# A change to a kernel

A Trainium2 kernel in raw Bass. Each change is traced through the code before it is run; then its result is given, and at the end why.

## The inputs

The reference program's inputs, by name, type and shape:

~~~text
x: float32 [2, 256, 256]
ctx_768: float32 [2, 4096, 192]
mask_BxS_bf1: bool [2, 256]
mask_BxS2_bf1: bool [2, 4096]
L0_xattn_Wq: float32 [256, 256]
L0_xattn_bq: float32 [256]
L0_xattn_Wk: float32 [192, 256]
L0_xattn_bk: float32 [256]
L0_xattn_Wv: float32 [192, 256]
L0_xattn_bv: float32 [256]
L0_xattn_Wo: float32 [256, 256]
L0_xattn_bo: float32 [256]
L0_attn_Uq: float32 [8, 32, 32]
L0_attn_Vq: float32 [8, 32, 32]
L0_attn_bq: float32 [8, 32]
L0_attn_Uk: float32 [8, 32, 32]
L0_attn_Vk: float32 [8, 32, 32]
L0_attn_bk: float32 [8, 32]
L0_attn_Uv: float32 [8, 32, 32]
L0_attn_Vv: float32 [8, 32, 32]
L0_attn_bv: float32 [8, 32]
L0_ffn_gate_w: float32 [16, 256]
L0_ffn_w1: float32 [16, 256, 128]
L0_ffn_w3: float32 [16, 256, 128]
L0_ffn_w2: float32 [16, 128, 256]
L1_xattn_Wq: float32 [256, 128]
L1_xattn_Wk: float32 [192, 128]
L1_xattn_Wv: float32 [192, 256]
L1_xattn_W_film_in: float32 [256, 512]
L1_xattn_b_film_in: float32 [512]
L1_xattn_W_film_out: float32 [256, 512]
L1_xattn_b_film_out: float32 [512]
L1_xattn_g_norm_in: float32 [256]
L1_xattn_b_norm_in: float32 [256]
L1_xattn_g_norm_out: float32 [256]
L1_xattn_b_norm_out: float32 [256]
L1_xattn_g_ffn: float32 [256]
L1_xattn_b_ffn: float32 [256]
L1_xattn_W1: float32 [256, 1024]
L1_xattn_b1: float32 [1024]
L1_xattn_W2: float32 [1024, 256]
L1_xattn_b2: float32 [256]
L1_xattn_log_dt: float32 [256]
L1_xattn_A_re: float32 [256, 64]
L1_xattn_A_im: float32 [256, 64]
L1_xattn_C_re: float32 [256, 64]
L1_xattn_C_im: float32 [256, 64]
L1_xattn_D_skip: float32 [256]
L1_xattn_mod_gate: float32 []
L1_attn_W_Q: float32 [8, 256, 32]
L1_attn_W_K: float32 [8, 256, 32]
L1_attn_W_V: float32 [8, 256, 32]
L1_attn_W_G: float32 [256, 256]
L1_attn_W_O: float32 [256, 256]
L1_attn_gn_weight: float32 [256]
L1_attn_gn_bias: float32 [256]
L1_ffn_W: float32 [32, 256, 256]
L1_ffn_b: float32 [32, 256]
L1_ffn_ids: int32 [8]
L1_ffn_weights: float32 [8]
~~~

## The kernel

This version passes the check below. Parts that the changes do not touch are left out, as marked.

~~~python
# ... lines 1 to 5 stand in the diff
F32 = mybir.dt.float32
# ... lines 7 to 12 stand in the diff
P = 128
D = 256
DC = 192
DCM = DC - P
NB = 2
S = 256
T = NB * S
NT = T // P
S2 = 4096
H0, D0 = 16, 16
BLK = 512
NBB = S2 // BLK
NBLK = NB * NBB
NH = NB * H0
NCH = S2 // P
# ... lines 28 to 31 left out
class Flag:
    def __init__(self, sem, base):
        self.sem, self.base, self.n = sem, base, 0
    def up(self, ins, by=1):
        self.n += by
        return ins.then_inc(self.sem, by)
    def at(self, n):
        return self.sem, self.base + n
class Steps:
    def __init__(self, eng, own):
        self.eng, self.own, self.last = eng, own, None
    def do(self, ins, flag=None):
        flag = flag or self.own
        flag.up(ins)
        self.last = flag
    def wait(self):
        if self.last:
            self.eng.wait_ge(*self.last.at(self.last.n))
    def then(self, ins, flag=None):
        self.do(ins, flag)
        self.wait()
def constants():
    w = 2 * np.pi * (np.arange(S)[None, :] + 0.5) * np.arange(S)[:, None] / (2 * S)
    dft = np.stack([np.cos(w), np.sin(w), np.cos(w).T / S, np.sin(w).T / S]).astype(np.float32)
    heads, width, base_len = 8, 32, 512.0
    pos = np.arange(S, dtype=np.float64)[None, :]
    base = ((np.arange(0, width, 2) + 0.4 * width) / (1.4 * width))[:, None]
    scale = base ** (pos / base_len)
    angle = pos / 10000.0 ** (np.arange(width // 2) / (width // 2))[:, None]
    gamma = 1 - np.exp(np.linspace(math.log(1 / 32), math.log(1 / 512), heads))[:, None]
    sign = np.tile([-1.0, 1.0], width // 2)[:, None]
    tabs = []
    for power in (1, -1):
        for f, s in ((np.cos, 1.0), (np.sin, sign)):
            t = np.repeat(f(angle) * scale ** power, 2, axis=0) * s
            tabs.append((t[None] * (gamma ** (power * pos))[:, None, :]).reshape(heads * width, S))
# ... lines 68 to 82 stand in the diff
        flags[-1].append(f)
        return f
    def run(*programs):
        with nc.allow_non_contiguous_dma(reason="short vectors and small transposed weights"):
            for program in programs:
                program()
    def row(name):
        return ins[name].rearrange("(a n) -> a n", a=1)
    def halves(name):
        return ins[name].rearrange("(k p) n -> p k n", p=P)
    phase_begins()
    bank = nc.alloc_psum_tensor("bank", [P, 8, 512], F32)
    ident = sb("ident", [P, P])
    identb = sb("identb", [P, P], BF16)
    ones = sb("ones", [P, 512])
    zeros = sb("zeros", [P, 512])
    x = sb("x", [P, NT, D])
    xn = sb("xn", [P, NT, D])
    xT = sb("xT", [P, 2, T])
# ... lines 102 to 104 left out
    x_in, ident_made, identb_made = flag("x_in"), flag("ident_made"), flag("identb_made")
    zeros_made, ones_made = flag("zeros_made"), flag("ones_made")
    ln_var, ln_root, ln_made = flag("ln_var"), flag("ln_root"), flag("ln_made")
    turned, xT_made = flag("turned"), flag("xT_made")
    proj_made, x_added = flag("proj_made"), flag("x_added")
    vec = Steps(dve, flag("vec"))
    gps = Steps(pool, flag("gps"))
# ... lines 112 to 120 left out
        ident_made.up(pool.affine_select(out=ident[:, :], in_=ident[:, :], compare_op=ALU.not_equal, fill=1.0,
                                         base=0, pattern=[[-1, P]], channel_multiplier=1))
    run(start_sync, start_pool, start_vector)
    def norm_vector(dst, src):
        for i in range(NT):
            vec.do(dve.bn_stats(stats[:, i, :], src[:, i, :]))
        vec.wait()
        for i in range(NT):
            vec.do(dve.bn_aggr(mv[:, i, :], stats[:, i, :]))
        vec.wait()
        ln_var.up(dve.tensor_scalar(rstd[:, :], mv[:, :, 1], EPS, None, ALU.add))
        dve.wait_ge(*ln_root.at(ln_var.n))
        vec.then(dve.reciprocal(rstd[:, :], rstd[:, :]))
        for i in range(NT):
            vec.do(dve.tensor_scalar(dst[:, i, :], src[:, i, :], mv[:, i, 0:1], rstd[:, i:i + 1],
                                     ALU.subtract, ALU.mult), ln_made)
# ... lines 137 to 139 left out
    def turn_tensor(src, banks=(0, 1)):
        for kt in range(2):
            for i in range(NT):
                t = pe.transpose(bank[:, banks[kt], i * P:(i + 1) * P], src(i, kt), ident[:, :])
            turned.up(t)
    def turn_scalar(k, banks=(0, 1)):
        for kt in range(2):
            act.wait_ge(*turned.at(2 * k + kt + 1))
            xT_made.up(act.copy(xT[:, kt, :], bank[:, banks[kt], :]))
    def project_tensor(srcT, w, bias, first_bank):
        for i in range(NT):
            for kt in range(2):
                t = pe.matmul(bank[:, first_bank + i, 0:D], srcT[:, kt, i * P:(i + 1) * P], w[:, kt, :],
                              start=(kt == 0), stop=(kt == 1 and bias is None))
            if bias is not None:
                t = pe.matmul(bank[:, first_bank + i, 0:D], ones[0:1, 0:P], bias, start=False, stop=True)
            proj_made.up(t)
    def add_vector(k, first_bank):
        for i in range(NT):
            dve.wait_ge(*proj_made.at(NT * k + i + 1))
            vec.do(dve.tensor_tensor(x[:, i, :], bank[:, first_bank + i, 0:D], x[:, i, :], ALU.add), x_added)
    def tokens_of(a):
        return lambda i, kt: a[:, i, kt * P:(kt + 1) * P]
# ... lines 163 to 170 stand in the diff
    are, aim, cre, cim = (sb(n, [P, 2, NSTATE]) for n in ("are", "aim", "cre", "cim"))
    wch = [sb(f"wch{c}", [P, 2, NSTATE]) for c in "ri"]
    wr, wi, AR_, AI_, CR_, CI_, er, ei, fr, fi, g1, g2, rabs = (sb(n, [P, W2S]) for n in (
        "wr", "wi", "A_r", "A_i", "C_r", "C_i", "er", "ei", "fr", "fi", "g1", "g2", "rabs"))
    s4_in, wch_made, s4_turned, s4T_made, rabs_made = (flag(n) for n in (
# ... lines 176 to 178 left out
    def s4_scalar():
        for tile, n in ((are, "A_re"), (aim, "A_im"), (cre, "C_re"), (cim, "C_im")):
            s4_in.up(act.dma_start(tile[:, :, :], ins["L1_xattn_" + n].rearrange("(t p) n -> p t n", p=P)), 16)
        s4_in.up(act.dma_start(ldt[:, :], ins["L1_xattn_log_dt"].rearrange("(t p) -> p t", p=P)), 16)
        act.wait_ge(*s4_turned.at(1))
        for k, dst in enumerate(s4_dst):
            s4T_made.up(act.copy(dst[:, :], bank[:, 6 + k // 4, k % 4 * P:(k % 4 + 1) * P]))
    def s4_vector():
# ... lines 187 to 189 left out
        vec.then(dve.tensor_scalar(dt_n[:, :], ldt[:, :], 1.0 / math.log(2.0), BIG, ALU.mult, ALU.add))
        vec.then(dve.tensor_scalar(dt_n[:, :], dt_n[:, :], BIG, None, ALU.subtract))
        vec.then(dve.tensor_scalar(dt_r[:, :], dt_n[:, :], -LN2_HI, None, ALU.mult))
        vec.then(dve.tensor_tensor(dt_r[:, :], ldt[:, :], dt_r[:, :], ALU.add))
        vec.then(dve.tensor_scalar(dt_p[:, :], dt_n[:, :], -(math.log(2.0) - LN2_HI), None, ALU.mult))
        vec.then(dve.tensor_tensor(dt_r[:, :], dt_r[:, :], dt_p[:, :], ALU.add))
        vec.then(dve.tensor_scalar(dt_p[:, :], dt_r[:, :], 1.0 / math.factorial(8), 1.0 / math.factorial(7),
                                   ALU.mult, ALU.add))
        for k in range(6, -1, -1):
            vec.then(dve.tensor_tensor(dt_p[:, :], dt_p[:, :], dt_r[:, :], ALU.mult))
            vec.then(dve.tensor_scalar(dt_p[:, :], dt_p[:, :], 1.0 / math.factorial(k), None, ALU.add))
        vec.then(dve.tensor_scalar(dt_i[:, :], dt_n[:, :], 127.0, 2.0 ** 23, ALU.add, ALU.mult))
        vec.then(dve.tensor_tensor(dt_p[:, :], dt_p[:, :], dt_i[:, :].bitcast(F32), ALU.mult))
        for dst, src in zip(wch, (are, aim)):
# ... lines 204 to 214 left out
        for k, src in enumerate(s4_src):
# ... lines 216 to 236 left out
    k_parts_d = nc.dram_tensor("k_parts_d", [NB * D, 3, S2], BF16).ap()
    k1_parts_d = nc.dram_tensor("k1_parts_d", [NB * P, 3, S2], BF16).ap()
    ctx_d = ins["ctx_768"].rearrange("b (n c p) d -> (b n) p c d", p=P, c=BLK // P)
    MS = ((0, 0), (1, P), (2, 2 * D))
    pad_made, wkv_in, wq_in, q_made, q_split, q_stored = (flag(n) for n in (
        "pad_made", "wkv_in", "wq_in", "q_made", "q_split", "q_stored"))
# ... lines 243 to 251 left out
    def keys_sync():
# ... lines 253 to 260 left out
        for n in range(NBLK):
# ... lines 262 to 264 left out
            for m in range(3):
                sp.wait_ge(*kl_done.at(6 * n + 2 * m + 2))
                dst, row0 = (k_parts_d, b * D + m * P) if m < 2 else (k1_parts_d, b * P)
# ... lines 268 to 274 left out
        for name, at, n in (("L0_xattn_Wk", 0, D), ("L0_xattn_Wv", D, D), ("L1_xattn_Wk", 2 * D, P)):
# ... lines 276 to 320 left out
    def keys_vector():
# ... lines 322 to 324 left out
        for mt in range(2):
            dve.wait_ge(*q_made.at(mt + 1))
            if mt:
                vec.wait()
# ... lines 329 to 385 left out
    G = S2 // BLK
# ... lines 387 to 486 left out
    def heads_tensor():
        def max_chunk(n, u):
            qt, c, i = u // 8, u % 8, n % 4
# ... lines 490 to 503 left out
        def scores(n, g):
            b0, at = 2 + 2 * (g % 2), G * n + g
# ... lines 506 to 509 left out
            for c in range(4):
                k0 = (4 * g + c) * P
# ... lines 512 to 561 left out
    def heads_scalar():
# ... lines 563 to 582 left out
        for n in range(NH):
            for g in range(G):
                if g == G - 1 and n + 1 < NH:
                    rows_copy(n + 1)
                at, b0 = G * n + g, 2 + 2 * (g % 2)
# ... lines 588 to 597 left out
    def heads_vector():
# ... lines 599 to 601 left out
        def max_rows_step(n, k):
            part = (k - 1) // 2
# ... lines 604 to 610 left out
            src = nmax if part == 0 else nres
# ... lines 612 to 653 left out
        for i in range(NT):
            b, qt = i // 2, i % 2
# ... lines 656 to 741 left out
    def low_scalar():
        def exps(i):
            act.wait_ge(*mA_made.at(i + 1))
            if i:
                act.wait_ge(*sA_turned.at(i))
            for h in range(HA):
                sA_made.up(act.activation(sA[:, h, :], bank[:, h % 4, (h // 4) * S:(h // 4 + 1) * S], ACT.Exp,
                                          bias=mA[:, h:h + 1]))
# ... lines 750 to 762 left out
    def low_vector():
# ... lines 764 to 790 left out
        vec.wait()
# ... lines 792 to 809 left out
        flag(n) for n in ("gate_in", "gw_turned", "gwT_made", "lg_made", "nm_made", "prob_made", "gu_made", "gate_done",
                          "hid_done", "y_made", "y_added"))
# ... lines 812 to 833 left out
        def up(e):
            j = e % 2
            pe.wait_ge(*w_in[e % 4].at(48 * (e // 4 + 1)))
            if e >= 2:
                pe.wait_ge(*hid_done.at(e - 1))
            for k in range(2):
                for kt in range(2):
                    t = pe.matmul(bank[:, 2 * j + k, :], w13[e % 4][:, k, kt, :], xT[:, kt, :], start=(kt == 0), stop=(kt == 1))
            gu_made.up(t)
# ... lines 843 to 868 left out
    def moe_vector():
# ... lines 870 to 881 left out
        vec.wait()
        for i in range(NT):
            vec.do(dve.max(best[:, i, :], prob[:, i, :]))
        vec.wait()
        for k in range(PAD):
            vec.do(dve.memset(best[:, :, TOP + k:TOP + k + 1], -1.0 - k))
        vec.wait()
        for i in range(NT):
            vec.do(dve.match_replace(rest[:, i, :], best[:, i, :], prob[:, i, :], 0.0))
        vec.then(dve.tensor_reduce(den[:, :], best[:, :, 0:TOP], AX.X, ALU.add))
        vec.do(dve.reciprocal(den[:, :], den[:, :]))
        vec.then(dve.tensor_tensor(weight[:, :, :], prob[:, :, 0:NE], rest[:, :, 0:NE], ALU.subtract))
        for i in range(NT):
            vec.do(dve.tensor_scalar(weight[:, i, :], weight[:, i, :], den[:, i:i + 1], None, ALU.mult))
        vec.wait()
# ... lines 897 to 902 left out
        def add(e):
# ... lines 904 to 907 left out
            for i in range(NT):
                y_added.up(dve.scalar_tensor_tensor(x[:, i, :], bank[:, 4 + 2 * j + i // 2, (i % 2) * D:(i % 2 + 1) * D],
                                                    weight[:, i, e:e + 1], x[:, i, :], ALU.mult, ALU.add))
        times_gate(0)
        for e in range(NE):
            if e + 1 < NE:
                times_gate(e + 1)
            add(e)
        dve.wait_ge(*y_added.at(NT * NE))
    run(moe_sync, moe_vector, moe_scalar, moe_tensor)
    phase_ends()
    H1, D1, KTOP = 4, 32, 32
    phase_begins()
# ... lines 921 to 937 stand in the diff
    K_made, kst_act, kst_dve, K_stored, KT_in, Kf_made, Kf_copied = (flag(n) for n in (
        "K_made", "kst_act", "kst_dve", "K_stored", "KT_in", "Kf_made", "Kf_copied"))
# ... lines 940 to 946 stand in the diff
            q1_stored.up(sp.dma_start(q1_parts_d[b * P:(b + 1) * P, :, :], q1p[:, :, b * S:(b + 1) * S]), 16)
        sp.wait_ge(*mrow_made.at(1))
        q1_stored.up(sp.dma_start(mask_d, mrow[:, :]), 16)
        sp.wait_ge(*kst_act.at(4))
        sp.wait_ge(*kst_dve.at(4))
        for q in range(4):
            for t in range(2):
                at = t * P + q * 32
                K_stored.up(sp.dma_start(K_d.rearrange("(a b) d -> b a d", b=LB)[:, :, at:at + 32],
                                         kst[32 * q:32 * q + LB, :, t, :]), 16)
# ... lines 957 to 959 left out
    def prep_tensor():
# ... lines 961 to 964 left out
        for kt in range(2):
            t = pe.matmul(bank[:, 2, :], wq1[:, kt, :], xT[:, kt, :], start=(kt == 0), stop=(kt == 1))
        q1_made.up(t)
        pe.wait_ge(*powers_made.at(1))
        for t_ in range(2):
            hs = slice(t_ * NSTATE, (t_ + 1) * NSTATE)
            for g in range(32):
                at = (t_ * 32 + g) * LA
                for c in range(2):
                    for q in range(4):
                        t = pe.matmul(bank[32 * q:32 * q + LB, 4 + at // 512, at % 512:at % 512 + LA],
# ... lines 976 to 982 stand in the diff
            for ft in range(2):
                for lt in range(2):
                    t = pe.matmul(bank[:, 4 + c, ft * D:(ft + 1) * D], tabs[:, c, lt, ft * P:(ft + 1) * P], KT[:, lt, :],
# ... lines 986 to 988 left out
    def prep_scalar():
# ... lines 990 to 993 left out
        for q in range(4):
            rows = slice(32 * q, 32 * q + LB)
            kst_act.up(act.copy(kst[rows, :, 0, :].rearrange("p a g -> p g a"), kp[rows, 0, :, :]))
        for c in range(2):
            act.wait_ge(*Kf_made.at(c + 1))
            Kf_copied.up(act.copy(Kf[:, c, :, :].rearrange("p f d -> p (f d)"), bank[:, 4 + c, :]))
    def prep_vector():
        norm_vector(xt, x)
        vec.wait()
        norm_vector(xh, xt)
        dve.wait_ge(*q1_made.at(1))
# ... lines 1005 to 1011 stand in the diff
            kst_dve.up(dve.tensor_copy(kst[rows, :, 1, :].rearrange("p a g -> p g a"), kp[rows, 1, :, :]))
# ... lines 1013 to 1273 stand in the diff
    vecs = sb("vecs", [P, 7, D])
    mgate = sb("mgate", [P, 1])
    W1 = sb("W1", [P, 2, HID])
# ... lines 1277 to 1281 left out
    Xf = sb("Xf", [P, 2, 2, NB, D])
    Yf = sb("Yf", [P, 2, 2, NB, D])
    tmpf = sb("tmpf", [P, NB, D])
# ... lines 1285 to 1290 stand in the diff
        "Xf_made", "Xf_copied", "Yf_made", "y_back", "hf_made", "ff_up", "ffh_made", "ff_down"))
    def film_sync():
        film_in.up(sp.dma_start(wv1[:, :], ins["L1_xattn_Wv"][0:P, :]), 16)
        film_in.up(sp.dma_start(wv2[:, :], ins["L1_xattn_Wv"][P:DC, :]), 16)
        film_in.up(sp.dma_start(mgate[:, :], ins["L1_xattn_mod_gate"].rearrange("(a n) -> a n", a=1).to_broadcast([P, 1])), 16)
# ... lines 1296 to 1301 stand in the diff
        ff_in.up(sp.dma_start(W2[:, :, :], halves("L1_xattn_W2")), 16)
        ff_in.up(sp.dma_start(b2[:, :], row("L1_xattn_b2")), 16)
        ff_in.up(sp.dma_start(b1[:, :], ins["L1_xattn_b1"].rearrange("(k p) -> p k", p=P)), 16)
    def film_tensor():
# ... lines 1306 to 1310 left out
        for k in range(2):
            if k:
                pe.wait_ge(*mod_copied.at(NT))
            for i in range(NT):
                for kt in range(2):
                    pe.matmul(bank[:, 4 + i, :], ctT[:, kt, i * P:(i + 1) * P], film[:, k, kt, :], start=(kt == 0), stop=False)
# ... lines 1317 to 1322 stand in the diff
                    t = pe.matmul(bank[:, c * 2 + ft, :], tabs[:, c, lt, ft * P:(ft + 1) * P], xhv[:, lt, :, :],
                                  start=(lt == 0), stop=(lt == 1))
                Xf_made.up(t)
        pe.wait_ge(*Yf_made.at(4))
        for nt in range(2):
            for k, (c, ft) in enumerate(((0, 0), (0, 1), (1, 0), (1, 1))):
                t = pe.matmul(bank[:, nt, :], tabs[:, 2 + c, ft, nt * P:(nt + 1) * P],
# ... lines 1330 to 1335 left out
        for m in range(MT):
            if m >= 2:
                pe.wait_ge(*ffh_made.at(m - 1))
            for kt in range(2):
                t = pe.matmul(bank[:, 2 + m % 2, :], W1[:, kt, m * P:(m + 1) * P], xT[:, kt, :], start=(kt == 0), stop=(kt == 1))
# ... lines 1341 to 1343 left out
        for i in range(NT):
            for m in range(MT):
                pe.matmul(bank[:, 4 + i, 0:D], ffh[:, m, i * P:(i + 1) * P], W2[:, m, :], start=(m == 0), stop=False)
            ff_down.up(pe.matmul(bank[:, 4 + i, 0:D], ones[0:1, 0:P], b2[0:1, :], start=False, stop=True))
    def film_scalar():
        for m in range(2):
            act.wait_ge(*ct_made.at(m + 1))
            ctT_made.up(act.copy(ctT[:, m, :], bank[:, m, :]))
# ... lines 1352 to 1367 left out
    def film_vector():
# ... lines 1369 to 1396 left out
        vec.wait()
# ... lines 1398 to 1405 left out
        vec.wait()
# ... lines 1407 to 1510 left out
    def ret_vector():
# ... lines 1512 to 1517 left out
        for n, c in enumerate("QK"):
            for m in range(2):
                dve.wait_ge(*rot_made.at(2 * n + m + 1))
                ctab, stab = (rtab[:, 2 * n + k, m:m + 1, :].to_broadcast([P, NB, S]) for k in range(2))
                turned_q, raw_c, raw_s, part = (a.rearrange("p (b s) -> p b s", b=NB) for a in (
# ... lines 1523 to 1628 left out
~~~

## The check

Each version is built for the chip and then run in the instruction-level simulator with its race detector on. The run must end, and the outputs must be finite and agree with the reference within bounds. A version can fail by a data race, a semaphore race, a deadlock, NaN or inf, wrong values, a read of memory that it has not written, or a refusal by the build. The simulator fills memory that was never written with NaN and refuses most reads of bytes that still belong to an earlier tile.

## Change 1, to the kernel above

~~~diff
--- before.py
+++ after.py
@@ -1,5 +1,4 @@
 import math
-from contextlib import ExitStack
 import numpy as np
 import concourse.bass as bass
 from concourse import mybir
@@ -7,6 +6,7 @@
 BF16 = mybir.dt.bfloat16
 I32 = mybir.dt.int32
 U8 = mybir.dt.uint8
+BYTES = {F32: 4, BF16: 2, I32: 4, U8: 1}
 ALU = mybir.AluOpType
 ACT = mybir.ActivationFunctionType
 AX = mybir.AxisListType
@@ -68,15 +68,21 @@
     return {"dft": dft, "rotary": np.stack(tabs).astype(np.float32)}
 def build(nc, ins, out):
     pe, act, dve, pool, sp = nc.tensor, nc.scalar, nc.vector, nc.gpsimd, nc.sync
-    scopes, flags, idle = [], [], []
+    END = nc.sbuf_usable_end // 32 * 32
+    marks, flags, idle = [], [], []
+    spot = [-(-nc.sbuf_base // 32) * 32]
     def sb(name, shape, dt=F32):
-        return scopes[-1].enter_context(nc.sbuf_tensor(name, shape, dt))
-    def phase_begins():
-        scopes.append(ExitStack())
+        size = -(-math.prod(shape[1:]) * BYTES[dt] // 32) * 32
+        spot[0] += size
+        assert spot[0] <= END, (name, spot[0] - END)
+        return nc.alloc_sbuf_tensor_at(name, shape, dt, offset=spot[0] - size)
+    def phase_begins(at=None):
+        marks.append(spot[0])
+        spot[0] = spot[0] if at is None else at
         flags.append([])
     def phase_ends():
         nc.all_engine_barrier()
-        scopes.pop().close()
+        spot[0] = marks.pop()
         idle.extend((f.sem, f.base + f.n) for f in flags.pop())
     def flag(name):
         f = Flag(*idle.pop(0)) if idle else Flag(nc.alloc_semaphore(name), 0)
@@ -163,8 +169,11 @@
     NSTATE, LA, LB = 64, 32, 8
     W2S = 2 * NSTATE
     HALVINGS = 10
+    below = spot[0]
+    spot[0] = END - 8 * 32 * (LA + LB) * 4
     Ap = [sb(f"Ap{c}", [P, 4, LA, 32]) for c in "ri"]
     Bp = [sb(f"Bp{c}", [P, 4, LB, 32]) for c in "ri"]
+    spot[0] = below
     phase_begins()
     ldt, dt_n, dt_r, dt_p = (sb(n, [P, 2]) for n in ("ldt", "dt_n", "dt_r", "dt_p"))
     dt_i = sb("dt_i", [P, 2], I32)
@@ -921,17 +930,17 @@
     xt = sb("xt", [P, NT, D])
     xh = sb("xh", [P, NT, D])
     c0T = [sb("c0T1", [P, T]), sb("c0T2", [DCM, T])]
+    Kf = sb("Kf", [P, 2, 2, D])
+    phase_begins()
     tabs = sb("tabs", [P, 4, 2, S])
     KT = sb("KT", [P, 2, D])
-    Kf = sb("Kf", [P, 2, 2, D])
-    phase_begins()
     wq1 = sb("wq1", [P, 2, P])
     m8 = sb("m8", [NB, S2], U8)
+    mrow = sb("mrow", [NB, S2], BF16)
     q1f, q1r, q1p = sb("q1f", [P, T]), sb("q1r", [P, T]), sb("q1p", [P, 3, T], BF16)
-    mrow = sb("mrow", [NB, S2], BF16)
     kst = sb("kst", [P, LA, 2, 32])
+    mask_d = nc.dram_tensor("mask_d", [NB, S2], BF16).ap()
     q1_parts_d = nc.dram_tensor("q1_parts_d", [NB * P, 3, S], BF16).ap()
-    mask_d = nc.dram_tensor("mask_d", [NB, S2], BF16).ap()
     K_d = nc.dram_tensor("K_d", [S, D], F32).ap()
     wq1_in, mask_in, tabs_in, q1_made, q1_split, q1_stored, mrow_made = (flag(n) for n in (
         "wq1_in", "mask_in", "tabs_in", "q1_made", "q1_split", "q1_stored", "mrow_made"))
@@ -940,7 +949,7 @@
     def prep_sync():
         wq1_in.up(sp.dma_start(wq1[:, :, :], halves("L1_xattn_Wq")), 16)
         mask_in.up(sp.dma_start(m8[:, :], ins["mask_BxS2_bf1"]), 16)
-        for k in range(4):
+        for k in range(2):
             tabs_in.up(sp.dma_start(tabs[:, k, :, :], ins["dft"][k].rearrange("(t p) n -> p t n", p=P)), 16)
         sp.wait_ge(*q1_split.at(1))
         for b in range(NB):
@@ -976,7 +985,7 @@
                                       Bp[c][hs, q, :, g], Ap[c][hs, q, :, g], start=(c == 0), stop=(c == 1))
         K_made.up(t)
         pe.wait_ge(*KT_in.at(16))
-        pe.wait_ge(*tabs_in.at(64))
+        pe.wait_ge(*tabs_in.at(32))
         pe.wait_ge(*kst_act.at(4))
         pe.wait_ge(*kst_dve.at(4))
         for c in range(2):
@@ -1005,7 +1014,7 @@
         vec.then(dve.tensor_scalar(q1f[:, :], bank[:, 2, :], 1.0 / math.sqrt(D1), None, ALU.mult))
         split3_vector(lambda k: q1p[:, k, :], q1f[:, :], q1r[:, :], q1_split)
         dve.wait_ge(*mask_in.at(16))
-        mrow_made.up(dve.tensor_scalar(mrow[:, :], m8[:, :], 1e30, -1e30, ALU.mult, ALU.add))
+        mrow_made.up(dve.tensor_scalar(mrow[:, :], m8[:, :], 1e18, -1e18, ALU.mult, ALU.add))
         dve.wait_ge(*K_made.at(1))
         for q in range(4):
             rows = slice(32 * q, 32 * q + LB)
@@ -1013,261 +1022,305 @@
     run(prep_sync, prep_vector, prep_scalar, prep_tensor)
     phase_ends()
     phase_begins()
-    NS1 = 3 * D1
-    NM = NB * H1
+    NTL, NGRP = NB * 2 * H1, NB * 2
     GC = 128
     NG = S2 // GC
-    HC = NCH // 2
-    NGR = NCH // 4
-    GROUPS = (((0, 0), (0, 1), (1, 0)), ((0, 2), (2, 0), (1, 1)))
-    k1s = [sb(f"k1s{g}", [NS1 + 1, S2], BF16) for g in range(2)]
-    q1s = [sb(f"q1s{g}", [NS1 + 1, S], BF16) for g in range(2)]
-    Sc = [sb(f"Sc{j}", [P, S2]) for j in range(2)]
-    Ex = [sb(f"Ex{j}", [P, S2]) for j in range(2)]
-    amean = sb("amean", [P, 2, S2])
+    HALF = S2 // 2
+    NQ = 8
+    NEX = 10
+    LOW = -3e38
+    STEEP = 2.0 ** 66
+    K1s = sb("K1s", [P, H1, S2], BF16)
+    qA = sb("qA", [P, NB * H1, S], BF16)
+    mq = sb("mq", [P, S2], BF16)
+    qB = mq[0:64, 0:NB * H1 * S].rearrange("p (m q) -> p m q", m=NB * H1)
+    total = [sb(f"total{i}", [P, S2]) for i in range(3)]
+    work = [sb(f"work{i}", [P, S2]) for i in range(3)]
+    spare = sb("spare", [P, S2])
+    below = sb("below", [P, S2], BF16)
+    onesb, minus = sb("onesb", [P, P], BF16), sb("minus", [P, P], BF16)
     cand = sb("cand", [P, NG, 8])
     cleft = sb("cleft", [P, NG * 8])
     top = [sb(f"top{j}", [P, KTOP]) for j in range(2)]
     rest8 = sb("rest8", [P, 8])
     worst, over = sb("worst", [P, 1]), sb("over", [P, 1])
     over_i = [sb(f"over_i{j}", [1, 1], I32) for j in range(2)]
-    thr = [sb(f"thr{j}", [P, 1]) for j in range(2)]
-    ntop = [sb(f"ntop{j}", [P, 1]) for j in range(2)]
+    nmt = [sb(f"nmt{j}", [P, 2]) for j in range(2)]
+    steep_thr = sb("steep_thr", [P, 2])
     etop = sb("etop", [P, KTOP])
-    ssum = [sb(f"ssum{j}", [P, 1]) for j in range(2)]
-    aT = [sb(f"aT{j}", [P, 4, P]) for j in range(2)]
-    c0 = sb("c0", [P, NT, DC])
+    ssum, lsum, ebias = (sb(n, [P, 2]) for n in ("ssum", "lsum", "ebias"))
+    cn = [sb(f"cn{j}", [P, 4, DC]) for j in range(2)]
+    aT = [xT[:, j, :].rearrange("p (c q) -> p c q", c=4) for j in range(2)]
+    c0 = xn[:, :, 0:DC]
     tm8 = sb("tm8", [P, NT], U8)
     tmask = sb("tmask", [P, NT])
     ctxn_d = ins["ctx_768"].rearrange("b (c p) d -> b p c d", p=P)
-    cn = [Sc[j][:, 0:HC * DC].rearrange("p (c d) -> p c d", c=HC) for j in range(2)]
-    NSEL, NEX = 15, 10
     flagged = dve.alloc_register("flagged")
-    pads_made, mean_zeroed, stack1_in, s_made, s_copied, sel, ex_made = (flag(n) for n in (
-        "pads_made", "mean_zeroed", "stack1_in", "s_made", "s_copied", "sel", "ex_made"))
-    flag_summed, flag_in, exact, kept, sum_made, share_made, scaled, added = (flag(n) for n in (
-        "flag_summed", "flag_in", "exact", "kept", "sum_made", "share_made", "scaled", "added"))
-    mean_turned, aT_made, c0_made, c0_copied, tm_in, c0_masked, c0_turned, c0T_made = (flag(n) for n in (
-        "mean_turned", "aT_made", "c0_made", "c0_copied", "tm_in", "c0_masked", "c0_turned", "c0T_made"))
+    k1_in = [flag(f"k1_in{h}") for h in range(H1)]
+    q1_in, mask1_in, consts_made = flag("q1_in"), flag("mask1_in"), flag("consts_made")
     cn_in = [flag(f"cn_in{j}") for j in range(2)]
+    s_made, s_taken, sel, over_made, over_summed, over_in, exact, picked = (flag(n) for n in (
+        "s_made", "s_taken", "sel", "over_made", "over_summed", "over_in", "exact", "picked"))
+    lsum_made, ebias_made, added, below_made, e_summed = (flag(n) for n in (
+        "lsum_made", "ebias_made", "added", "below_made", "e_summed"))
+    total_turned, aT_made, c0_made, c0_copied, tm_in, tmask_made, c0_masked, c0_turned, c0T_made = (flag(n) for n in (
+        "total_turned", "aT_made", "c0_made", "c0_copied", "tm_in", "tmask_made", "c0_masked", "c0_turned", "c0T_made"))
+    def home(t):
+        return total[t // H1 % 3] if t % H1 == 0 else work[(3 * (t // H1) + t % H1 - 1) % 3]
+    def nth_added(t):
+        return 3 * (t // H1) + t % H1
+    def pieces_before(s):
+        return 4 + 4 * min(s, NTL - 1) + 4 * max(0, min(s, NTL + 2) - 2)
+    def nth_piece(t, k):
+        return pieces_before(t - 1) + 4 * (3 <= t) + k if t else k
+    def nth_cut(t, k):
+        return pieces_before(t + 2) + k
+    def quads(s):
+        grp, k = (s - 6) // H1, (s - 6) % H1
+        return [(grp, n) for n in ((0, 1), (2, 3, 4), (5, 6, 7), ())[k]] if s >= 6 and grp < NGRP else []
     def best_sync():
-        def stack(m):
-            if m:
-                sp.wait_ge(*s_made.at(8 * m))
-            kd, qd = k1_parts_d[m * D1:(m + 1) * D1, :, :], q1_parts_d[m * D1:(m + 1) * D1, :, :]
-            for g in range(2):
-                for s, (kp_, qp) in enumerate(GROUPS[g]):
-                    stack1_in.up(sp.dma_start(k1s[g][s * D1:(s + 1) * D1, :], kd[:, kp_, :]), 16)
-                    stack1_in.up(sp.dma_start(q1s[g][s * D1:(s + 1) * D1, :], qd[:, qp, :]), 16)
-            stack1_in.up(sp.dma_start(k1s[0][NS1:NS1 + 1, :], mask_d[m // H1:m // H1 + 1, :]), 16)
-        def load_context(b, j):
-            sp.wait_ge(*kept.at(8 * b + 7 + j))
-            cn_in[j].up(sp.dma_start(cn[j], ctxn_d[b][:, j * HC:(j + 1) * HC, :]), 16)
-        sp.wait_ge(*pads_made.at(4))
-        stack(0)
+        def load_keys(b, h):
+            if b:
+                sp.wait_ge(*s_made.at(nth_cut(H1 + h, 3) + 1))
+            kd = k1_parts_d[b * P + h * D1:b * P + (h + 1) * D1, :, :]
+            for s, part in enumerate((0, 1, 2, 0)):
+                k1_in[h].up(sp.dma_start(K1s[s * D1:(s + 1) * D1, h, :], kd[:, part, :]), 16)
+        load_keys(0, 0)
         for b in range(NB):
-            for h in range(1, H1):
-                stack(b * H1 + h)
-            load_context(b, 0)
-            if b + 1 < NB:
-                stack((b + 1) * H1)
-            load_context(b, 1)
+            mask1_in.up(sp.dma_start(mq[64 + 32 * b:65 + 32 * b, :], mask_d[b:b + 1, :]), 16)
+        qd = q1_parts_d.rearrange("(m d) s q -> d m s q", d=D1)
+        for s, part in enumerate((0, 0, 0, 2)):
+            q1_in.up(sp.dma_start(qA[s * D1:(s + 1) * D1, :, :], qd[:, :, part, :]), 16)
+        for s in range(2):
+            q1_in.up(sp.dma_start(qB[s * D1:(s + 1) * D1, :, :], qd[:, :, 1, :]), 16)
+        for h in range(1, H1):
+            load_keys(0, h)
         tm_in.up(sp.dma_start(tm8[:, :], ins["mask_BxS_bf1"].rearrange("b (t p) -> p (b t)", p=P)), 16)
+        next_keys = {2: 0, 4: 1, 7: 2, 10: 3}
+        for at in range(NQ * NGRP):
+            if at in next_keys:
+                load_keys(1, next_keys[at])
+            if at >= 2:
+                sp.wait_ge(*c0_made.at(at - 1))
+            cn_in[at % 2].up(sp.dma_start(cn[at % 2][:, :, :], ctxn_d[at // (2 * NQ)][:, at % NQ * 4:at % NQ * 4 + 4, :]), 16)
     def best_tensor():
-        def score(r):
-            j = r % 2
-            if j == 0:
-                pe.wait_ge(*stack1_in.at(16 * 13 * (r // 2 + 1)))
+        def piece(t, k, nth, cut):
+            b, qt, h = t // 8, t // H1 % 2, t % H1
+            q = slice(qt * P, (qt + 1) * P)
+            b0, r = 2 * (nth % 3), 64 + 32 * b
+            if nth >= 3:
+                pe.wait_ge(*s_taken.at(nth - 2))
+            keys = [slice((2 * k + c) * 512, (2 * k + c + 1) * 512) for c in range(2)]
+            for c in range(2):
+                pe.matmul(bank[:, b0 + c, :], onesb[r:r + 1, :], mq[r:r + 1, keys[c]], start=True, stop=False)
+                pe.matmul(bank[:, b0 + c, :], qA[:, b * H1 + h, q], K1s[:, h, keys[c]], start=False, stop=False)
+                m = pe.matmul(bank[:, b0 + c, :], qB[:, b * H1 + h, q], K1s[0:64, h, keys[c]], start=False, stop=not cut)
+                if cut:
+                    m = pe.matmul(bank[:, b0 + c, :], minus[:, :], below[:, keys[c]], start=False, stop=True)
+            s_made.up(m)
+        def score(t, k):
+            if k == 0:
+                pe.wait_ge(*k1_in[t % H1].at(64 * (t // 8 + 1)))
+                pe.wait_ge(*mask1_in.at(32))
+            piece(t, k, nth_piece(t, k), False)
+        def cut_score(t, k):
+            if k == 0:
+                pe.wait_ge(*below_made.at(t + 1))
+            piece(t, k, nth_cut(t, k), True)
+        def sum_over(t):
+            pe.wait_ge(*over_made.at(t + 1))
+            if t:
+                pe.wait_ge(*over_in.at(t))
+            pe.wait_ge(*aT_made.at(sum(len(quads(s)) for s in range(t + 1))))
+            over_summed.up(pe.matmul(bank[0:1, 6, 0:1], over[:, :], ones[:, 0:1], start=True, stop=True))
+        def turn_quad(grp, n):
+            at = NQ * grp + n
+            pe.wait_ge(*added.at(2 * (3 * grp + 2) + 1 + n // 4))
+            if at:
+                pe.wait_ge(*aT_made.at(at))
+            pe.wait_ge(*over_in.at(min(NTL, 4 * grp + 6 + (n >= 2) + (n >= 5))))
+            for c in range(4):
+                k0 = (4 * n + c) * P
+                m = pe.transpose(bank[:, 6, c * P:(c + 1) * P], total[grp % 3][:, k0:k0 + P], ident[:, :])
+            total_turned.up(m)
+        def weigh_quad(grp, n):
+            at = NQ * grp + n
+            pe.wait_ge(*aT_made.at(at + 1))
+            pe.wait_ge(*cn_in[at % 2].at(16 * (at // 2 + 1)))
+            if n == 0 and grp >= 2:
+                pe.wait_ge(*c0_copied.at(grp - 1))
+            for c in range(4):
+                m = pe.matmul(bank[:, 7, grp % 2 * 256:grp % 2 * 256 + DC], aT[at % 2][:, c, :], cn[at % 2][:, c, :],
+                              start=(n == 0 and c == 0), stop=(n == NQ - 1 and c == 3))
+            c0_made.up(m)
+        pe.wait_ge(*consts_made.at(2))
+        pe.wait_ge(*q1_in.at(96))
+        for k in range(4):
+            score(0, k)
+        for s in range(NTL + 6):
+            if 1 <= s <= NTL:
+                sum_over(s - 1)
+            if 2 <= s < NTL + 2:
+                for k in range(4):
+                    cut_score(s - 2, k)
             for k in range(4):
-                at, b0 = 4 * r + k, 2 * (k % 2)
-                if at >= 2:
-                    pe.wait_ge(*s_copied.at(at - 1))
-                for c in range(2):
-                    k0 = (2 * k + c) * 512
-                    for g in range(2):
-                        t = pe.matmul(bank[:, b0 + c, :], q1s[g][:, j * P:(j + 1) * P], k1s[g][:, k0:k0 + 512],
-                                      start=(g == 0), stop=(g == 1))
-                s_made.up(t)
-        def sum_flags(r):
-            pe.wait_ge(*sel.at(NSEL * (r + 1)))
-            if r:
-                pe.wait_ge(*flag_in.at(r))
-            flag_summed.up(pe.matmul(bank[0:1, 6, 0:1], over[:, :], ones[:, 0:1], start=True, stop=True))
-        def turn_group(b, n):
-            qt, g = n // NGR, n % NGR
-            if n >= 2:
-                pe.wait_ge(*aT_made.at(2 * NGR * b + n - 1))
-            for c in range(4):
-                k0 = (4 * g + c) * P
-                t = pe.transpose(bank[:, n % 2, c * P:(c + 1) * P], amean[:, qt, k0:k0 + P], ident[:, :])
-            mean_turned.up(t)
-        for b in range(NB):
-            score(8 * b)
-            for r in range(8 * b, 8 * b + 8):
-                sum_flags(r)
-                if r < 8 * b + 7:
-                    score(r + 1)
-            pe.wait_ge(*added.at(8 * (b + 1)))
-            pe.wait_ge(*s_copied.at(32 * (b + 1)))
-            turn_group(b, 0)
-            for n in range(2 * NGR):
-                qt, g = n // NGR, n % NGR
-                if n + 1 < 2 * NGR:
-                    turn_group(b, n + 1)
-                pe.wait_ge(*aT_made.at(2 * NGR * b + n + 1))
-                pe.wait_ge(*cn_in[4 * g // HC].at(16 * (b + 1)))
-                for c in range(4):
-                    t = pe.matmul(bank[:, 2 + qt, 0:DC], aT[n % 2][:, c, :], cn[4 * g // HC][:, (4 * g + c) % HC, :],
-                                  start=(g == 0 and c == 0), stop=(g == NGR - 1 and c == 3))
-                c0_made.up(t)
-            pe.wait_ge(*c0_copied.at(2 * (b + 1)))
-            pe.wait_ge(*aT_made.at(2 * NGR * (b + 1)))
-        pe.wait_ge(*c0_masked.at(NT))
+                if s + 1 < NTL:
+                    score(s + 1, k)
+                if k < len(quads(s)):
+                    turn_quad(*quads(s)[k])
+                if 1 <= k <= len(quads(s)):
+                    weigh_quad(*quads(s)[k - 1])
         for k, (lo, n) in enumerate(((0, P), (P, DCM))):
             for i in range(NT):
-                t = pe.transpose(bank[0:n, 4 + k, i * P:(i + 1) * P], c0[:, i, lo:lo + n], ident[:, :])
-            c0_turned.up(t)
+                if k == 0:
+                    pe.wait_ge(*c0_masked.at(i + 1))
+                m = pe.transpose(bank[0:n, 4 + k, i * P:(i + 1) * P], c0[:, i, lo:lo + n], ident[:, :])
+            c0_turned.up(m)
     def best_scalar():
-        def copy_scores(r):
+        def copy_scores(t, k):
+            nth = nth_piece(t, k)
+            b0 = 2 * (nth % 3)
+            act.wait_ge(*s_made.at(nth + 1))
+            if t % H1 == 0 and t >= 3 * H1:
+                act.wait_ge(*total_turned.at(NQ * (t // H1 - 2)))
+            if t % H1 and nth_added(t) > 3:
+                act.wait_ge(*added.at(2 * (nth_added(t) - 3)))
+            s_taken.up(act.copy(home(t)[:, k * 1024:(k + 1) * 1024], bank[:, b0:b0 + 2, :].rearrange("p c n -> p (c n)")))
+        def mark_below(t):
+            j = t % 2
+            act.wait_ge(*picked.at(t + 1))
+            if t >= 2:
+                act.wait_ge(*ebias_made.at(t - 1))
+            e_summed.up(act.activation(etop[:, :], top[j][:, :], ACT.Exp, bias=nmt[j][:, 0:1], accum_out=ssum[:, j:j + 1]))
+            if t:
+                act.wait_ge(*s_made.at(nth_cut(t - 1, 3) + 1))
+            below_made.up(act.activation(below[:, :], home(t)[:, :], ACT.Relu, bias=steep_thr[:, j:j + 1], scale=-STEEP))
+            act.wait_ge(*e_summed.at(t + 1))
+            lsum_made.up(act.activation(lsum[:, j:j + 1], ssum[:, j:j + 1], ACT.Ln, scale=float(H1)))
+        def exps(t, k):
+            nth = nth_cut(t, k)
+            b0 = 2 * (nth % 3)
+            if k == 0:
+                act.wait_ge(*ebias_made.at(t + 1))
+            act.wait_ge(*s_made.at(nth + 1))
+            s_taken.up(act.activation(home(t)[:, k * 1024:(k + 1) * 1024], bank[:, b0:b0 + 2, :].rearrange("p c n -> p (c n)"),
+                                      ACT.Exp, bias=ebias[:, t % 2:t % 2 + 1]))
+        def copy_quad(grp, n):
+            at = NQ * grp + n
+            act.wait_ge(*total_turned.at(at + 1))
+            if at >= 2:
+                act.wait_ge(*c0_made.at(at - 1))
+            aT_made.up(act.copy(xT[:, at % 2, :], bank[:, 6, :]))
+        act.preload_act_table_set("natural_log_exp_and_others")
+        for k in range(4):
+            copy_scores(0, k)
+        for s in range(NTL + 6):
+            if 2 <= s < NTL + 2:
+                for k in range(4):
+                    exps(s - 2, k)
+            if 1 <= s <= NTL:
+                mark_below(s - 1)
             for k in range(4):
-                b0 = 2 * (k % 2)
-                act.wait_ge(*s_made.at(4 * r + k + 1))
-                if r >= 2:
-                    act.wait_ge(*kept.at(r - 1))
-                if r == 8:
-                    act.wait_ge(*c0_made.at(2 * NGR))
-                s_copied.up(act.copy(Sc[r % 2][:, k * 1024:(k + 1) * 1024],
-                                     bank[:, b0:b0 + 2, :].rearrange("p c n -> p (c n)")))
-        def exps(r):
-            act.wait_ge(*sel.at(NSEL * r + 4))
-            if r >= 2:
-                act.wait_ge(*added.at(r - 1))
-            ex_made.up(act.activation(Ex[r % 2][:, :], Sc[r % 2][:, :], ACT.Exp, bias=ntop[r % 2][:, :]))
-        def sum_best(r):
-            act.wait_ge(*exact.at(NEX * (r + 1)))
-            if r:
-                act.wait_ge(*share_made.at(2 * r))
-            sum_made.up(act.activation(etop[:, :], top[r % 2][:, :], ACT.Exp, bias=ntop[r % 2][:, :],
-                                       accum_out=ssum[r % 2][:, :]))
-        def scale(r):
-            act.wait_ge(*share_made.at(2 * (r + 1)))
-            act.wait_ge(*kept.at(r + 1))
-            scaled.up(act.activation(Ex[r % 2][:, :], Ex[r % 2][:, :], ACT.Copy, scale=ssum[r % 2][:, 0:1]))
-        for b in range(NB):
-            copy_scores(8 * b)
-            for r in range(8 * b, 8 * b + 8):
-                exps(r)
-                if r > 8 * b:
-                    sum_best(r - 1)
-                if r < 8 * b + 7:
-                    copy_scores(r + 1)
-                if r > 8 * b:
-                    scale(r - 1)
-            sum_best(8 * b + 7)
-            scale(8 * b + 7)
-            for n in range(2 * NGR):
-                act.wait_ge(*mean_turned.at(2 * NGR * b + n + 1))
-                if n >= 2:
-                    act.wait_ge(*c0_made.at(2 * NGR * b + n - 1))
-                aT_made.up(act.copy(aT[n % 2][:, :, :].rearrange("p c q -> p (c q)"), bank[:, n % 2, :]))
+                if s + 1 < NTL:
+                    copy_scores(s + 1, k)
+                if k < len(quads(s)):
+                    copy_quad(*quads(s)[k])
         for k, n in enumerate((P, DCM)):
             act.wait_ge(*c0_turned.at(k + 1))
             c0T_made.up(act.copy(c0T[k][:, :], bank[0:n, 4 + k, :]))
     def best_vector():
-        def take8(n, k, dst, src, left, count, per, done):
-            dve.wait_ge(*count.at(per * n + done))
-            count.up(dve.max(dst, src))
-            dve.wait_ge(*count.at(per * n + done + 1))
-            count.up(dve.match_replace(left, dst, src, -3e38))
-        def select(r):
-            j = r % 2
-            if r:
-                dve.wait_ge(*sel.at(NSEL * r))
-            if r >= 2:
-                dve.wait_ge(*share_made.at(2 * (r - 1)))
-            for k in range(4):
-                dve.wait_ge(*s_copied.at(4 * r + k + 1))
-                for g in range(NG // 4 * k, NG // 4 * (k + 1)):
-                    t = dve.max(cand[:, g, :], Sc[j][:, g * GC:(g + 1) * GC])
-            sel.up(t)
-            take8(r, 0, top[j][:, 0:8], cand[:, :, :].rearrange("p g k -> p (g k)"), cleft[:, :], sel, NSEL, 1)
-            sel.up(dve.tensor_scalar(ntop[j][:, :], top[j][:, 0:1], -1.0, None, ALU.mult))
-        def select_rest(r):
-            j = r % 2
+        def candidates(t, k):
+            dve.wait_ge(*s_taken.at(nth_piece(t, k) + 1))
+            for g in range(8 * k, 8 * k + 8):
+                m = dve.max(cand[:, g, :], home(t)[:, g * GC:(g + 1) * GC])
+            sel.up(m)
+        def take8(dst, src, left, done):
+            dve.wait_ge(*done.at(done.n))
+            done.up(dve.max(dst, src))
+            dve.wait_ge(*done.at(done.n))
+            done.up(dve.match_replace(left, dst, src, LOW))
+        def rounds(t):
+            j = t % 2
+            if t >= 2:
+                dve.wait_ge(*lsum_made.at(t - 1))
+            take8(top[j][:, 0:8], cand[:, :, :].rearrange("p g k -> p (g k)"), cleft[:, :], sel)
             for k in range(1, KTOP // 8):
-                take8(r, k, top[j][:, 8 * k:8 * k + 8], cleft[:, :], cleft[:, :], sel, NSEL, 2 * k + 2)
-            sel.up(dve.tensor_reduce(worst[:, :], cand[:, :, 7], AX.X, ALU.max))
-            dve.wait_ge(*sel.at(NSEL * r + 11))
+                take8(top[j][:, 8 * k:8 * k + 8], cleft[:, :], cleft[:, :], sel)
+            dve.tensor_reduce(worst[:, :], cand[:, :, 7], AX.X, ALU.max)
+            dve.wait_ge(*sel.at(sel.n))
             sel.up(dve.max(rest8[:, :], cleft[:, :]))
-            sel.up(dve.tensor_copy(thr[j][:, :], top[j][:, KTOP - 1:KTOP]))
-            dve.wait_ge(*sel.at(NSEL * r + 13))
-            sel.up(dve.tensor_tensor(worst[:, :], worst[:, :], rest8[:, 0:1], ALU.max))
-            dve.wait_ge(*sel.at(NSEL * r + 14))
-            sel.up(dve.tensor_scalar(over[:, :], worst[:, :], thr[j][:, 0:1], None, ALU.is_ge))
-        def flags_to_sbuf(r):
-            dve.wait_ge(*flag_summed.at(r + 1))
-            flag_in.up(dve.tensor_copy(over_i[r % 2][:, :], bank[0:1, 6, 0:1]))
-        def keep_best(r):
-            j = r % 2
-            dve.wait_ge(*flag_in.at(r + 1))
-            dve.wait_ge(*ex_made.at(r + 1))
+            dve.wait_ge(*sel.at(sel.n))
+            over_made.up(dve.tensor_scalar(over[:, :], worst[:, :], rest8[:, 0:1], top[j][:, KTOP - 1:KTOP], ALU.max, ALU.is_ge))
+        def over_to_sbuf(t):
+            dve.wait_ge(*over_summed.at(t + 1))
+            over_in.up(dve.tensor_copy(over_i[t % 2][:, :], bank[0:1, 6, 0:1]))
+        def settle(t):
+            j = t % 2
+            dve.wait_ge(*over_in.at(t + 1))
             dve.reg_load(flagged, over_i[j][0:1, 0:1])
             with dve.If_ne(flagged, 0):
-                for k in range(KTOP // 8):
-                    take8(r, k, top[j][:, 8 * k:8 * k + 8], Sc[j][:, :], Sc[j][:, :], exact, NEX, 2 * k)
-                dve.wait_ge(*exact.at(NEX * r + 8))
-                exact.up(dve.tensor_scalar(Sc[j][:, :], Sc[j][:, :], -3e38, 2.0, ALU.is_equal, ALU.mult))
-                exact.up(dve.memset(thr[j][:, :], 1.0))
+                take8(top[j][:, 0:8], home(t)[:, :], spare[:, :], exact)
+                for k in range(1, KTOP // 8):
+                    take8(top[j][:, 8 * k:8 * k + 8], spare[:, :], spare[:, :], exact)
+                dve.wait_ge(*exact.at(NEX * t + 8))
+                exact.up(dve.tensor_scalar(spare[:, :], spare[:, :], LOW, -1e18, ALU.not_equal, ALU.mult))
+                dve.wait_ge(*exact.at(NEX * t + 9))
+                exact.up(dve.tensor_tensor(home(t)[:, :], home(t)[:, :], spare[:, :], ALU.add))
             with dve.If_eq(flagged, 0):
                 dve.sem_inc(exact.sem, NEX)
-            dve.wait_ge(*exact.at(NEX * (r + 1)))
-            kept.up(dve.scalar_tensor_tensor(Ex[j][:, :], Sc[j][:, :], thr[j][:, 0:1], Ex[j][:, :], ALU.is_ge, ALU.mult))
-        def share(r):
-            j = r % 2
-            dve.wait_ge(*sum_made.at(r + 1))
-            share_made.up(dve.tensor_scalar(ssum[j][:, :], ssum[j][:, :], float(H1), None, ALU.mult))
-            dve.wait_ge(*share_made.at(2 * r + 1))
-            share_made.up(dve.reciprocal(ssum[j][:, :], ssum[j][:, :]))
-        for g in range(2):
-            pads_made.up(dve.memset(q1s[g][NS1:NS1 + 1, :], 1.0 if g == 0 else 0.0))
-            pads_made.up(dve.memset(k1s[g][NS1:NS1 + 1, :], 0.0))
-        for b in range(NB):
-            for r in range(8 * b, 8 * b + 8):
-                select(r)
-                if r > 8 * b:
-                    keep_best(r - 1)
-                select_rest(r)
-                if r > 8 * b:
-                    share(r - 1)
-                flags_to_sbuf(r)
-            keep_best(8 * b + 7)
-            share(8 * b + 7)
-            for qt in range(2):
-                dve.wait_ge(*c0_made.at(2 * NGR * b + NGR * (qt + 1)))
-                c0_copied.up(dve.tensor_copy(c0[:, b * 2 + qt, :], bank[:, 2 + qt, 0:DC]))
+            dve.wait_ge(*exact.at(NEX * (t + 1)))
+            dve.tensor_scalar(nmt[j][:, :], top[j][:, 0:KTOP:KTOP - 1], -1.0, None, ALU.mult)
+            picked.up(dve.tensor_scalar(steep_thr[:, j:j + 1], top[j][:, KTOP - 1:KTOP], STEEP, None, ALU.mult))
+        def exp_bias(t):
+            j = t % 2
+            dve.wait_ge(*lsum_made.at(t + 1))
+            if t >= 2:
+                dve.wait_ge(*s_taken.at(nth_cut(t - 2, 3) + 1))
+            ebias_made.up(dve.tensor_scalar(ebias[:, j:j + 1], nmt[j][:, 0:1], nmt[j][:, 1:2], lsum[:, j:j + 1],
+                                            ALU.subtract, ALU.subtract))
+        def copy_c0(grp):
+            dve.wait_ge(*c0_made.at(NQ * (grp + 1)))
+            if grp == 0:
+                dve.wait_ge(*tmask_made.at(1))
+            c0_copied.up(dve.tensor_copy(c0[:, grp, :], bank[:, 7, grp % 2 * 256:grp % 2 * 256 + DC]))
+            dve.wait_ge(*c0_copied.at(grp + 1))
+            c0_masked.up(dve.tensor_scalar(c0[:, grp, :], c0[:, grp, :], tmask[:, grp:grp + 1], None, ALU.mult))
+        consts_made.up(dve.memset(onesb[:, :], 1.0))
+        consts_made.up(dve.tensor_scalar(minus[:, :], identb[:, :], -1.0, None, ALU.mult))
         dve.wait_ge(*tm_in.at(16))
-        vec.do(dve.tensor_copy(tmask[:, :], tm8[:, :]))
-        vec.wait()
-        dve.wait_ge(*c0_copied.at(NT))
-        for i in range(NT):
-            c0_masked.up(dve.tensor_scalar(c0[:, i, :], c0[:, i, :], tmask[:, i:i + 1], None, ALU.mult))
+        tmask_made.up(dve.tensor_copy(tmask[:, :], tm8[:, :]))
+        for s in range(NTL + 6):
+            for k in range(4):
+                if s < NTL:
+                    candidates(s, k)
+                if k == 0 and 1 <= s <= NTL:
+                    over_to_sbuf(s - 1)
+                if k == 1 and 1 <= s <= NTL:
+                    settle(s - 1)
+                if k == 3 and 1 <= s <= NTL:
+                    exp_bias(s - 1)
+            if s < NTL:
+                rounds(s)
+            if s >= 9 and (s - 9) % H1 == 0:
+                copy_c0((s - 9) // H1)
     def best_pool():
-        for b in range(NB):
-            if b:
-                pool.wait_ge(*mean_turned.at(2 * NGR * b))
-            mean_zeroed.up(pool.memset(amean[:, :, :], 0.0))
-            pool.wait_ge(*mean_zeroed.at(b + 1))
-            for r in range(8 * b, 8 * b + 8):
-                pool.wait_ge(*scaled.at(r + 1))
-                if r:
-                    pool.wait_ge(*added.at(r))
-                added.up(pool.tensor_tensor(amean[:, r % 2, :], amean[:, r % 2, :], Ex[r % 2][:, :], ALU.add))
+        for t in range(NTL):
+            if t % H1 == 0:
+                continue
+            for half in range(2):
+                part = slice(half * HALF, (half + 1) * HALF)
+                pool.wait_ge(*s_taken.at(nth_cut(t, 2 * half + 1) + 1))
+                if added.n:
+                    pool.wait_ge(*added.at(added.n))
+                acc = total[t // H1 % 3]
+                added.up(pool.tensor_tensor(acc[:, part], acc[:, part], home(t)[:, part], ALU.add))
     run(best_sync, best_pool, best_vector, best_scalar, best_tensor)
     phase_ends()
     HID = 4 * D
     MT = HID // P
     NAMES = ("g_norm_in", "b_norm_in", "g_norm_out", "b_norm_out", "g_ffn", "b_ffn", "D_skip")
     phase_begins()
+    tabs = sb("film_tabs", [P, 4, 2, S])
     wv1, wv2 = sb("wv1", [P, D]), sb("wv2", [DCM, D])
     film = sb("film", [P, 2, 2, 2 * D])
     bfilm = sb("bfilm", [1, 2, 2 * D])
@@ -1285,6 +1338,7 @@
     xt2 = sb("xt2", [P, NT, D])
     ffh = sb("ffh", [P, MT, T])
     VEC = {n: vecs[:, k, :] for k, n in enumerate(NAMES)}
+    film_tabs_in = flag("film_tabs_in")
     film_in, vecs_in, ff_in, ct_made, ctT_made, mod_made, mod_copied, xh_made = (flag(n) for n in (
         "film_in", "vecs_in", "ff_in", "ct_made", "ctT_made", "mod_made", "mod_copied", "xh_made"))
     Xf_made, Xf_copied, Yf_made, y_back, hf_made, ff_up, ffh_made, ff_down = (flag(n) for n in (
@@ -1296,6 +1350,8 @@
         for k, n in enumerate(("in", "out")):
             film_in.up(sp.dma_start(film[:, k, :, :], halves("L1_xattn_W_film_" + n)), 16)
             film_in.up(sp.dma_start(bfilm[:, k, :], row("L1_xattn_b_film_" + n)), 16)
+        for k in range(4):
+            film_tabs_in.up(sp.dma_start(tabs[:, k, :, :], ins["dft"][k].rearrange("(t p) n -> p t n", p=P)), 16)
         for k, n in enumerate(NAMES):
             vecs_in.up(sp.dma_start(vecs[:, k, :], row("L1_xattn_" + n).to_broadcast([P, D])), 16)
         ff_in.up(sp.dma_start(W1[:, :, :], halves("L1_xattn_W1")), 16)
@@ -1317,6 +1373,7 @@
                 mod_made.up(pe.matmul(bank[:, 4 + i, :], ones[0:1, 0:P], bfilm[0:1, k, :], start=False, stop=True))
         xhv = xh[:, :, :].rearrange("p (b t) d -> p t b d", b=NB)
         pe.wait_ge(*xh_made.at(1))
+        pe.wait_ge(*film_tabs_in.at(64))
         for c in range(2):
             for ft in range(2):
                 for lt in range(2):
~~~

### Trace

**Step 1. The diff by hunk.**
- Imports: `ExitStack` goes, `BYTES` comes.
- Allocator: `sb` places tiles at `spot[0]`; `phase_begins` and `phase_ends` push and pop it.
- `Ap`, `Bp`: pinned at `END - 40960`.
- Prep: `Kf` stays in the outer phase, `tabs` and `KT` move to the inner; two `tabs` loads, wait 32; mask 1e30 becomes 1e18.
- Best phase: rewritten. Score pieces use banks 0 to 5, bank 6 serves flags and transposes, bank 7 `c0`; new `total`, `work`, `below`; `aT` lies in `xT`, `c0` in `xn`.
- Film: own `tabs`, flag `film_tabs_in`, wait 64.

**Step 2. Can a phase overwrite `Ap`?** Ap takes 2 x 16384 and Bp 2 x 4096, together 40960, equal to 8*32*40*4. Formerly these lay beneath the phases that followed, so each unchanged phase fitted in the space less 40960. It therefore ends below the pinned range. The best phase may reach there, but the last printed reads are in `prep_tensor`, before the barrier.

**Step 3. Space of the best phase.** K1s 32768, qA 4096, mq 8192, total and work 49152 each, spare 16384, below 8192, onesb and minus 512, cand and cleft 2048, cn 6144, the small tiles 800: 177440. Beneath lie 17152 (ident to xT), xt, xh, c0T and Kf 16384, and the norm tiles. That gives 210976 plus lines 102 to 104, which are left out. The Trainium skill's SBUF page puts about 208 KiB (212992) as usable per partition. It fits if those lines hold only the small norm tiles.

**Step 4. Prep and film tables.** Prep reads `tabs[:, c, ...]` with c in 0, 1, and two loads give 32. Film loads four and waits 64 before its first printed read. `run` executes each program before `tabs` is rebound, and `spot[0] = below` runs before `below` is rebound.

**Step 5. Score operands.** Key parts (0,1,2,0) meet query parts (0,0,0,2), and qB adds part 1 against key parts 0 and 1: the same six products. Mask rows sit at 64 and 96, beside `onesb[r:r+1, :]`, and qB occupies `mq[0:64]`. The one-row matmul has `start=True` with M = 128, so all four quadrants are cleared. Does a row tile run beside another in one bank? The 128-row matmul follows it there and shares its rows; the next one-row matmul, after the 64-row one, goes to `b0 + 1`.

**Step 6. Piece numbers.** PE issues score(0), then per stage cut(s-2) and score(s+1). Score(1) begins at 4; score(3), at stage 2, at `pieces_before(2)+4` = 16; cut(0) at 12. Last, cut(15) begins at `pieces_before(17)` = 4+60+60 = 124. ACT takes them in the same order, and `s_taken.at(nth - 2)` frees the bank pair of piece nth-3.

**Step 7. Deadlock?** At stage s, `sum_over(s-1)` needs `rounds(s-1)`, which DVE issued at stage s-1. DVE `settle(s-1)` needs that sum, ACT `mark_below(s-1)` needs `picked` and cut(s-2), and cut(s-2) needs `below_made` from the stage before. Every arrow goes to work already issued. Key reload of head 0 at `at == 2` waits for cut(4) at stage 6; score(8) at stage 7 needs it. Head 3 at `at == 10` waits cut(7) at stage 9, needed at stage 10. No cycle appears.

**Step 8. Buffer reuse.** Tile 5 reuses tile 1's work slot: `nth_added` 4 waits `added.at(2)`. Tile 12 reuses total[0] after `total_turned.at(8)`, group 0 complete. `top`, `nmt` and `steep_thr` are rewritten after `lsum_made.at(t - 1)`; `ebias` after the previous exps of its column. Pool's halves wait for pieces 1 and 3 of the cut.

**Step 9. Bank 6 and bank 7.** In bank 6, transposes wait `over_in` and `aT_made`, and flag sums wait earlier quads' copies. In bank 7, does `weigh_quad(grp, 0)` wait for the copy of the other half? For grp 1, `over_in.at(10)` comes after `copy_c0(0)` on DVE's FIFO; grp 2 has `over_in.at(14)` likewise. For grp 3 the wait is capped at 16, issued in stage 16, while `copy_c0(2)` is in stage 17, and `c0_copied.at(2)` covers only groups 0 and 1. So matmuls into columns 256 up are not ordered after DVE's read of columns 0 to 191 in that bank. The PSUM page of the Trainium skill makes bank x quadrant the unit of collision. The copy needs only `c0_made.at(24)` and DVE's place in line; the matmul additionally follows cut(15), its exps, Pool's first-half addition and a transpose. The bytes are disjoint and overlap in time looks unlikely, so this is possible, not certain.

**Step 10. The cutoff.** `below = Relu(-STEEP*s + STEEP*thr)` is 0 for kept scores. A masked score gives 1e18 * 7.4e19 = 7.4e37, and -2e18 gives 1.5e38, both finite in bf16. The cut bank therefore holds s for a kept key and a hugely negative value elsewhere. Nothing subtracts thr from a kept score.

**Step 11. Is the exponent's bias the right normaliser?** `nmt` columns are the negated elements 0 and 31: -top0 and -thr. `ssum` is the sum of exp(top - top0), and `lsum` = ln(4*ssum). The weight must be exp(s - top0 - lsum). The code has `ebias[:, j:j + 1], nmt[j][:, 0:1], nmt[j][:, 1:2], lsum[:, j:j + 1], ALU.subtract, ALU.subtract`, which is (-top0 - (-thr)) - lsum = thr - top0 - lsum. `norm_vector` uses the same operand order for x minus mean. Exps then yields exp(s - top0 + thr)/(4*ssum): each row is multiplied by exp(thr).

**Step 12. Does anything cancel exp(thr)?** Tested at the bank (step 10 adds only mask, products and -below), at Pool (a plain sum over four heads), and at `copy_c0` (the token mask only). No printed line divides it out. The replaced code divided by H1*ssum with bias -top0, so weights summed to 1/4 per head. For thr = 1 the factor is 2.7, and heads get different factors. The 32nd best of 4096 scores is generally well above zero. The values stay finite.

**Step 13. Weighing.** The bias error happens on every schedule and skews `c0`, then film's modulation. The bank 7 order for group 3 is the rival, depending on how the detector treats disjoint columns. The forecast is finite wrong values, with a bank race second.

Verdict before the run: it gives wrong values (chance of passing: 7 in 100).

### Result

The version failed with a data race.

~~~text
PsumBankConflict: PSUM bank conflict (core 0): PE WRITE(bank) and the earlier DVE READ(bank) both use PSUM bank 7, partitions 0-31, and nothing orders them: the earlier instruction is DVE instruction #1971 and engine PE is only synchronized with DVE instructions through #1970.
Prior Instruction I-12514 : DVE TensorCopy wait:S[q_stored]>=1181 out=[dt.float32@xn_54_set+512:[[1024, 128], [1, 192]]] in=[dt.float32@bank_set+3584:[[4096, 128], [1, 192]]]  update:S[ctx_in0]++1
Current Instruction I-14504 :  PE Matmult wait:S[ctx_in0]>=900 out=[dt.float32@bank_set+3840:[[4096, 128], [1, 192]]] in=[dt.float32@cn0_10770_set:[[768, 128], [1, 192]], dt.float32@xT_55_set:[[1024, 128], [1, 128]]] start_tensor_calc=True stop_tensor_calc=False tile_size=(128, 128) tile_position=(0, 0) 
~~~

## Trying a fix

Step 9 found this: DVE #1971 copies group 2 (xn+512) from bank+3584, while the PE write at bank+3840 starts group 3. That start must wait for copy three. Step 11's independent value fault also needs mending: `ebias` must be `-top0 - lsum`, without the added threshold.

~~~diff
--- before.py
+++ after.py
@@ -1148,6 +1148,6 @@
             pe.wait_ge(*aT_made.at(at + 1))
             pe.wait_ge(*cn_in[at % 2].at(16 * (at // 2 + 1)))
-            if n == 0 and grp >= 2:
-                pe.wait_ge(*c0_copied.at(grp - 1))
+            if n == 0 and grp >= 1:
+                pe.wait_ge(*c0_copied.at(grp))
             for c in range(4):
                 m = pe.matmul(bank[:, 7, grp % 2 * 256:grp % 2 * 256 + DC], aT[at % 2][:, c, :], cn[at % 2][:, c, :],
@@ -1277,6 +1277,5 @@
             if t >= 2:
                 dve.wait_ge(*s_taken.at(nth_cut(t - 2, 3) + 1))
-            ebias_made.up(dve.tensor_scalar(ebias[:, j:j + 1], nmt[j][:, 0:1], nmt[j][:, 1:2], lsum[:, j:j + 1],
-                                            ALU.subtract, ALU.subtract))
+            ebias_made.up(dve.tensor_scalar(ebias[:, j:j + 1], nmt[j][:, 0:1], lsum[:, j:j + 1], None, ALU.subtract))
         def copy_c0(grp):
             dve.wait_ge(*c0_made.at(NQ * (grp + 1)))
~~~

Each group now starts in bank 7 only after the preceding group's copy. For group 3 the copy belongs to stage 17 and needs quads issued by stage 16, while the new wait is in stage 18, so no cycle appears. The corrected bias restores weights summing to one quarter per head. Remaining risk is another value or race fault after this point, hidden by the first stop. Chance of passing: 84 in 100.

The patched version passed the check.

The run confirms that the two hunks together pass; neither was tested alone, so the bias hunk is not proven by it, and the patched version was not run on a chip. The wait cures the race and gives up only the overlap of group 3's start with group 2's copy, since groups 1 and 2 were already ordered. The second column of `nmt` is now computed but unread. The same wait could stand in `turn_quad` at `n == 0`.

## Why change 1 failed

The Trainium skill's PSUM page decides it: two engines collide by bank and quadrant, disjoint columns included. Before the change, `pe.wait_ge(*c0_copied.at(2 * (b + 1)))` held PE until both copies of a batch were made. An overlap on a chip would be a real collision. The matmul also follows exps, a Pool add and a transpose, so overlap looks unlikely; not run.

The trace in hindsight. Step 9 had the exact pair. It then let "overlap in time looks unlikely" lower the finding, and step 13 ranked it behind the arithmetic, as depending "on how the detector treats disjoint columns". The PSUM page that step 9 cited had already settled disjoint columns. A detector of unordered accesses needs no overlap in time, so the missing wait stops the run before outputs are compared.

Steps 11 and 12 still read correctly: the failing bias carries a factor exp(thr) on kept weights. The patched version removes it, but no run tested that hunk alone, and whether the failing version's values would have missed the bounds was not run. The byte sum of step 3 and the piece numbers of step 6 recount correctly.

To carry over. When two halves of one PSUM bank alternate between a TensorE writer and a DVE reader, check for each group, the last included, that the writer is ordered after the copy of the other half, by its own wait or through another, and follow capped waits to their final value. Treat an order that rests only on timing as missing.
